# Phase A router: reordered output matmuls, transposes, logits and placement on the tensor engine, with the scalar engine's transpose copies moved to match

A Trainium2 kernel in raw Bass for eight cores, reviewed for correctness before it was run.

## The reference

~~~python
import numpy as np
import jax
import jax.numpy as jnp
def _softmax(x, axis=-1):
    return jax.nn.softmax(x, axis=axis)
def _gelu(x):
    return jax.nn.gelu(x, approximate=True)
def _silu(x):
    return jax.nn.silu(x)
def _sigmoid(x):
    return jax.nn.sigmoid(x)
def _layernorm(x, axis=-1, eps=1e-5):
    m = jnp.mean(x, axis=axis, keepdims=True)
    v = jnp.var(x, axis=axis, keepdims=True)
    return (x - m) / jnp.sqrt(v + eps)
def _scatter_add(tgt, idx, src, axis=0):
    return tgt.at[idx].add(src)
def _segment_sum(src, seg, n):
    return jax.ops.segment_sum(src, seg, n)
kernel_name = 'mk_hybrid_d1_jaxref_1024_26705f'
def setup_inputs(seed: int = 0):
    np.random.seed(seed)
    _w = jnp.asarray
    def _L0_attn_a_setup():
        import jax, jax.numpy as jnp
        import numpy as np
        B, L, D = (8, 4096, 1024)
        LN_EPS = 1e-05
        def _linear_attn(q, k, v):
            d = q.shape[-1]
            q = jax.nn.softmax(q, axis=-1) * d ** (-0.5)
            k = jax.nn.softmax(k, axis=-2)
            context = jnp.einsum('bld,ble->bde', k, v)
            return jnp.einsum('bld,bde->ble', q, context)
        def _layernorm(x, gamma, beta):
            mu = jnp.mean(x, axis=-1, keepdims=True)
            var = jnp.var(x, axis=-1, keepdims=True)
            return (x - mu) * jax.lax.rsqrt(var + LN_EPS) * gamma + beta
        key = jax.random.key(seed)
        ks = jax.random.split(key, 5)
        scale = 1.0 / np.sqrt(D)
        return {'x': jax.random.normal(ks[0], (B, L, D), dtype=jnp.float32), 'Wq': jax.random.normal(ks[1], (D, D), dtype=jnp.float32) * scale, 'Wk': jax.random.normal(ks[2], (D, D), dtype=jnp.float32) * scale, 'Wv': jax.random.normal(ks[3], (D, D), dtype=jnp.float32) * scale, 'Wo': jax.random.normal(ks[4], (D, D), dtype=jnp.float32) * scale, 'bo': jnp.zeros((D,), dtype=jnp.float32), 'gamma': jnp.ones((D,), dtype=jnp.float32), 'beta': jnp.zeros((D,), dtype=jnp.float32)}
    _L0_attn_a_in = _L0_attn_a_setup()
    def _L0_attn_b_setup():
        import jax, jax.numpy as jnp
        import numpy as np
        N_HEAD = 16
        D_MODEL = 1024
        HEAD_DIM = D_MODEL // N_HEAD
        LAMBDA_INIT = 0.8 - 0.6 * float(np.exp(-0.3 * 1))
        def _rms_norm(x):
            eps = jnp.finfo(x.dtype).eps
            return x * jax.lax.rsqrt(jnp.mean(jnp.square(x), axis=-1, keepdims=True) + eps)
        def _rotary_cos_sin(T, dim, base=10000.0):
            inv_freq = 1.0 / base ** (jnp.arange(0, dim, 2, dtype=jnp.float32) / dim)
            freqs = jnp.outer(jnp.arange(T, dtype=jnp.float32), inv_freq)
            return (jnp.cos(freqs), jnp.sin(freqs))
        def _apply_rotary(x, cos, sin):
            d = x.shape[-1] // 2
            c = cos[None, :, None, None, :]
            s = sin[None, :, None, None, :]
            x1, x2 = (x[..., :d], x[..., d:])
            return jnp.concatenate([x1 * c + x2 * s, -x1 * s + x2 * c], axis=-1)
        def _causal_attn(q, k, v, scale):
            T = q.shape[1]
            scores = jnp.einsum('bthd,bshd->bhts', q, k) * scale
            mask = jnp.tril(jnp.ones((T, T), dtype=bool))
            scores = jnp.where(mask, scores, -jnp.inf)
            w = jax.nn.softmax(scores, axis=-1)
            return jnp.einsum('bhts,bshd->bthd', w, v)
        key = jax.random.key(seed)
        ks = jax.random.split(key, 10)
        B, T, D = (1, 2048, D_MODEL)
        std = 0.02
        return {'x': jax.random.normal(ks[0], (B, T, D), jnp.float32), 'Wq': jax.random.normal(ks[1], (D, D), jnp.float32) * std, 'Wk': jax.random.normal(ks[2], (D, D), jnp.float32) * std, 'Wv': jax.random.normal(ks[3], (D, D), jnp.float32) * std, 'Wproj': jax.random.normal(ks[4], (D, D), jnp.float32) * std, 'lambda_q1': jax.random.normal(ks[5], (HEAD_DIM // 2,), jnp.float32) * 0.1, 'lambda_k1': jax.random.normal(ks[6], (HEAD_DIM // 2,), jnp.float32) * 0.1, 'lambda_q2': jax.random.normal(ks[7], (HEAD_DIM // 2,), jnp.float32) * 0.1, 'lambda_k2': jax.random.normal(ks[8], (HEAD_DIM // 2,), jnp.float32) * 0.1}
    _L0_attn_b_in = _L0_attn_b_setup()
    def _L0_ffn_setup():
        import jax, jax.numpy as jnp
        import numpy as np
        D_MODEL = 1024
        HIDDEN = int(4 * D_MODEL * 2 / 3)
        NUM_EXPERTS = 8
        TOP_K = 2
        B, T = (4, 4096)
        key = jax.random.key(seed)
        ks = jax.random.split(key, 10)
        s = 0.02
        return {'x': jax.random.normal(ks[0], (B, T, D_MODEL), dtype=jnp.float32), 'Wr': jax.random.normal(ks[1], (D_MODEL, NUM_EXPERTS), dtype=jnp.float32) * s, 'br': jnp.zeros((NUM_EXPERTS,), dtype=jnp.float32), 'W1': jax.random.normal(ks[2], (NUM_EXPERTS, D_MODEL, HIDDEN), dtype=jnp.float32) * s, 'b1': jnp.zeros((NUM_EXPERTS, HIDDEN), dtype=jnp.float32), 'W2': jax.random.normal(ks[3], (NUM_EXPERTS, D_MODEL, HIDDEN), dtype=jnp.float32) * s, 'b2': jnp.zeros((NUM_EXPERTS, HIDDEN), dtype=jnp.float32), 'W3': jax.random.normal(ks[4], (NUM_EXPERTS, HIDDEN, D_MODEL), dtype=jnp.float32) * s, 'b3': jnp.zeros((NUM_EXPERTS, D_MODEL), dtype=jnp.float32)}
    _L0_ffn_in = _L0_ffn_setup()
    _d = {
        "L0_attn_a_x": _L0_attn_a_in["x"],
        "L0_attn_a_Wq": _L0_attn_a_in["Wq"],
        "L0_attn_a_Wk": _L0_attn_a_in["Wk"],
        "L0_attn_a_Wv": _L0_attn_a_in["Wv"],
        "L0_attn_a_Wo": _L0_attn_a_in["Wo"],
        "L0_attn_a_bo": _L0_attn_a_in["bo"],
        "L0_attn_a_gamma": _L0_attn_a_in["gamma"],
        "L0_attn_a_beta": _L0_attn_a_in["beta"],
        "L0_attn_b_Wq": _L0_attn_b_in["Wq"],
        "L0_attn_b_Wk": _L0_attn_b_in["Wk"],
        "L0_attn_b_Wv": _L0_attn_b_in["Wv"],
        "L0_attn_b_Wproj": _L0_attn_b_in["Wproj"],
        "L0_attn_b_lambda_q1": _L0_attn_b_in["lambda_q1"],
        "L0_attn_b_lambda_k1": _L0_attn_b_in["lambda_k1"],
        "L0_attn_b_lambda_q2": _L0_attn_b_in["lambda_q2"],
        "L0_attn_b_lambda_k2": _L0_attn_b_in["lambda_k2"],
        "L0_ffn_Wr": _L0_ffn_in["Wr"],
        "L0_ffn_br": _L0_ffn_in["br"],
        "L0_ffn_W1": _L0_ffn_in["W1"],
        "L0_ffn_b1": _L0_ffn_in["b1"],
        "L0_ffn_W2": _L0_ffn_in["W2"],
        "L0_ffn_b2": _L0_ffn_in["b2"],
        "L0_ffn_W3": _L0_ffn_in["W3"],
        "L0_ffn_b3": _L0_ffn_in["b3"],
    }
    _x0 = _d["L0_attn_a_x"]
    _d["L0_attn_a_x"] = jax.random.normal(jax.random.fold_in(jax.random.key(seed), 1), (8, 2048, 1024), dtype=_x0.dtype)
    del _x0
    return _d
def reference(L0_attn_a_x, L0_attn_a_Wq, L0_attn_a_Wk, L0_attn_a_Wv, L0_attn_a_Wo, L0_attn_a_bo, L0_attn_a_gamma, L0_attn_a_beta, L0_attn_b_Wq, L0_attn_b_Wk, L0_attn_b_Wv, L0_attn_b_Wproj, L0_attn_b_lambda_q1, L0_attn_b_lambda_k1, L0_attn_b_lambda_q2, L0_attn_b_lambda_k2, L0_ffn_Wr, L0_ffn_br, L0_ffn_W1, L0_ffn_b1, L0_ffn_W2, L0_ffn_b2, L0_ffn_W3, L0_ffn_b3):
    def _L0_attn_a_ref(x, Wq, Wk, Wv, Wo, bo, gamma, beta):
        import jax, jax.numpy as jnp
        import numpy as np
        B, L, D = (8, 4096, 1024)
        LN_EPS = 1e-05
        def _linear_attn(q, k, v):
            d = q.shape[-1]
            q = jax.nn.softmax(q, axis=-1) * d ** (-0.5)
            k = jax.nn.softmax(k, axis=-2)
            context = jnp.einsum('bld,ble->bde', k, v)
            return jnp.einsum('bld,bde->ble', q, context)
        def _layernorm(x, gamma, beta):
            mu = jnp.mean(x, axis=-1, keepdims=True)
            var = jnp.var(x, axis=-1, keepdims=True)
            return (x - mu) * jax.lax.rsqrt(var + LN_EPS) * gamma + beta
        q = jnp.einsum('bld,de->ble', x, Wq)
        k = jnp.einsum('bld,de->ble', x, Wk)
        v = jnp.einsum('bld,de->ble', x, Wv)
        attn = _linear_attn(q, k, v)
        out = jnp.einsum('ble,ed->bld', attn, Wo) + bo
        return _layernorm(x + out, gamma, beta)
    def _L0_attn_b_ref(x, Wq, Wk, Wv, Wproj, lambda_q1, lambda_k1, lambda_q2, lambda_k2):
        import jax, jax.numpy as jnp
        import numpy as np
        N_HEAD = 16
        D_MODEL = 1024
        HEAD_DIM = D_MODEL // N_HEAD
        LAMBDA_INIT = 0.8 - 0.6 * float(np.exp(-0.3 * 1))
        def _rms_norm(x):
            eps = jnp.finfo(x.dtype).eps
            return x * jax.lax.rsqrt(jnp.mean(jnp.square(x), axis=-1, keepdims=True) + eps)
        def _rotary_cos_sin(T, dim, base=10000.0):
            inv_freq = 1.0 / base ** (jnp.arange(0, dim, 2, dtype=jnp.float32) / dim)
            freqs = jnp.outer(jnp.arange(T, dtype=jnp.float32), inv_freq)
            return (jnp.cos(freqs), jnp.sin(freqs))
        def _apply_rotary(x, cos, sin):
            d = x.shape[-1] // 2
            c = cos[None, :, None, None, :]
            s = sin[None, :, None, None, :]
            x1, x2 = (x[..., :d], x[..., d:])
            return jnp.concatenate([x1 * c + x2 * s, -x1 * s + x2 * c], axis=-1)
        def _causal_attn(q, k, v, scale):
            T = q.shape[1]
            scores = jnp.einsum('bthd,bshd->bhts', q, k) * scale
            mask = jnp.tril(jnp.ones((T, T), dtype=bool))
            scores = jnp.where(mask, scores, -jnp.inf)
            w = jax.nn.softmax(scores, axis=-1)
            return jnp.einsum('bhts,bshd->bthd', w, v)
        B, T, D = x.shape
        nh, hd = (N_HEAD, HEAD_DIM)
        q = (x @ Wq.T).reshape(B, T, 2, nh // 2, hd)
        k = (x @ Wk.T).reshape(B, T, 2, nh // 2, hd)
        v = (x @ Wv.T).reshape(B, T, nh // 2, 2 * hd)
        q, k = (_rms_norm(q), _rms_norm(k))
        cos, sin = _rotary_cos_sin(T, hd)
        q, k = (_apply_rotary(q, cos, sin), _apply_rotary(k, cos, sin))
        q1, q2 = (q[:, :, 0], q[:, :, 1])
        k1, k2 = (k[:, :, 0], k[:, :, 1])
        scale = 1.0 / jnp.sqrt(jnp.asarray(hd, x.dtype))
        y1 = _causal_attn(q1, k1, v, scale)
        y2 = _causal_attn(q2, k2, v, scale)
        lambda_1 = jnp.exp(jnp.sum(lambda_q1 * lambda_k1))
        lambda_2 = jnp.exp(jnp.sum(lambda_q2 * lambda_k2))
        lambda_full = lambda_1 - lambda_2 + LAMBDA_INIT
        y = (y1 - lambda_full * y2).reshape(B, T, D)
        return y @ Wproj.T
    def _L0_ffn_ref(x, Wr, br, W1, b1, W2, b2, W3, b3):
        import jax, jax.numpy as jnp
        import numpy as np
        D_MODEL = 1024
        HIDDEN = int(4 * D_MODEL * 2 / 3)
        NUM_EXPERTS = 8
        TOP_K = 2
        B, T = (4, 4096)
        logits = jnp.einsum('btd,de->bte', x, Wr) + br
        top_w, top_idx = jax.lax.top_k(logits, TOP_K)
        top_w = jax.nn.softmax(top_w, axis=-1)
        gate = jnp.sum(jax.nn.one_hot(top_idx, NUM_EXPERTS, dtype=x.dtype) * top_w[..., None], axis=-2)
        out = jnp.zeros_like(x)
        for e in range(NUM_EXPERTS):
            h = (x @ W1[e] + b1[e]) * jax.nn.silu(x @ W2[e] + b2[e])
            out = out + gate[..., e:e + 1] * (h @ W3[e] + b3[e])
        return out
    x = L0_attn_a_x
    x = x + _L0_attn_a_ref(_layernorm(x, axis=-1), L0_attn_a_Wq, L0_attn_a_Wk, L0_attn_a_Wv, L0_attn_a_Wo, L0_attn_a_bo, L0_attn_a_gamma, L0_attn_a_beta)
    x = x + _L0_ffn_ref(_layernorm(x, axis=-1), L0_ffn_Wr, L0_ffn_br, L0_ffn_W1, L0_ffn_b1, L0_ffn_W2, L0_ffn_b2, L0_ffn_W3, L0_ffn_b3)
    x = x + _L0_attn_b_ref(_layernorm(x, axis=-1), L0_attn_b_Wq, L0_attn_b_Wk, L0_attn_b_Wv, L0_attn_b_Wproj, L0_attn_b_lambda_q1, L0_attn_b_lambda_k1, L0_attn_b_lambda_q2, L0_attn_b_lambda_k2)
    x = x + _L0_ffn_ref(_layernorm(x, axis=-1), L0_ffn_Wr, L0_ffn_br, L0_ffn_W1, L0_ffn_b1, L0_ffn_W2, L0_ffn_b2, L0_ffn_W3, L0_ffn_b3)
    return x
~~~

## The kernel before

This version passed the check below.

Parts that the change does not touch are left out, as marked.

~~~python
import numpy as np
import ml_dtypes
import concourse.bass as bass
import concourse.mybir as mybir
from concourse.bass_utils import run_bass_kernel_spmd
F32 = mybir.dt.float32
BF16 = mybir.dt.bfloat16
U32 = mybir.dt.uint32
I32 = mybir.dt.int32
AF = mybir.ActivationFunctionType
ALU = mybir.AluOpType
AX = mybir.AxisListType
T = 2048
D = 1024
NLC = 16
NDK = 8
LT = 512
NLT = 4
H_RAW = 2730
HPAD = 2816
NHK = 22
NEXP = 8
LN_EPS = 1e-5
RMS_EPS = float(np.finfo(np.float32).eps)
LAMBDA_INIT = 0.8 - 0.6 * float(np.exp(-0.3 * 1))
NHEAD = 8
HD = 64
VDE = 129
PBF_COLS = 65536
PF_COLS = 18944
CAP = 560
TAIL = CAP - 512
REM = 42
NST = 5
REG = 2112
UNITS = 33
RING = 24
DUMP = 640
CONSTS = 10
XB = 5
XR = 4
X1 = 5
ZR = 3
GROUPS = ((0, 4), (4, 8), (8, 12), (12, 14), (14, 16))
NG = len(GROUPS)
EARLY = (tuple(range(12)), (0, 1, 2, 3, 4, 5) + tuple(range(12, 24)))
OVER_SEMS = ("o_arrive", "o_go", "o_done", "o_tab", "o_vec", "o_xg", "o_w3", "o_w12", "o_hmm", "o_yg", "o_sc0",
             "o_sc1", "o_sc2", "o_sc3", "o_xmm", "o_xtev", "o_sev", "o_hev", "o_ymm", "o_act", "o_dve")
B_WEIGHTS = ("bWq", "bWk", "bWv", "bWp")
class Lane:
    def __init__(self, eng, own):
        self.e = eng
        self.own = own
        self.n = 0
        self.reg = None
    def flag(self):
        if self.reg is None:
            self.reg = self.e.alloc_register("flag")
        return self.reg
# ... lines 60 to 102 left out
class Kernel:
    def __init__(self):
# ... lines 105 to 107 left out
        self.shared = [nc.alloc_semaphore(f"stage{k}") for k in range(52)]
        self.sems.update((name, nc.alloc_semaphore(name)) for name in OVER_SEMS)
        dt = {}
        dt["x"] = nc.dram_tensor("x", [T, D], F32, kind="ExternalInput").ap()
        for w in ("aWq", "aWk", "aWv", "aWo"):
            dt[w] = nc.dram_tensor(w, [D, D], F32, kind="ExternalInput").ap()
        for v in ("bo_b", "gamma_b", "beta_b"):
            dt[v] = nc.dram_tensor(v, [128, D], F32, kind="ExternalInput").ap()
        for w in B_WEIGHTS:
            dt[w] = nc.dram_tensor(w, [128, NDK * D], F32, kind="ExternalInput").ap()
        dt["lam"] = nc.dram_tensor("lam", [128, 128], F32, kind="ExternalInput").ap()
        dt["Wr"] = nc.dram_tensor("Wr", [D, NEXP], F32, kind="ExternalInput").ap()
        dt["br_b"] = nc.dram_tensor("br_b", [128, NEXP], F32, kind="ExternalInput").ap()
        dt["W12"] = nc.dram_tensor("W12", [NEXP, NHK, 128, 2048], F32, kind="ExternalInput").ap()
        dt["W3"] = nc.dram_tensor("W3", [NEXP, NHK // 2, 128, 2048], F32, kind="ExternalInput").ap()
        dt["b12"] = nc.dram_tensor("b12", [128, 2 * NEXP * NHK], F32, kind="ExternalInput").ap()
        dt["b12e"] = nc.dram_tensor("b12e", [NEXP, 128, 2 * NHK], F32, kind="ExternalInput").ap()
        dt["b3"] = nc.dram_tensor("b3", [128, NEXP * D // 128], F32, kind="ExternalInput").ap()
        dt["b3p"] = nc.dram_tensor("b3p", [3, NEXP, D], BF16, kind="Internal").ap()
        dt["triu"] = nc.dram_tensor("triu", [128, 128], BF16, kind="ExternalInput").ap()
        dt["ones_sq"] = nc.dram_tensor("ones_sq", [128, 128], BF16, kind="ExternalInput").ap()
        dt["ident"] = nc.dram_tensor("ident", [128, 128], BF16, kind="ExternalInput").ap()
        dt["tri8"] = nc.dram_tensor("tri8", [128, 64], F32, kind="ExternalInput").ap()
        dt["ebase"] = nc.dram_tensor("ebase", [128, NEXP], F32, kind="ExternalInput").ap()
        dt["row_init"] = nc.dram_tensor("row_init", [128, 2 * NLC * 4], U32, kind="ExternalInput").ap()
        dt["slot_init"] = nc.dram_tensor("slot_init", [NEXP * REG, 4], U32, kind="ExternalInput").ap()
        dt["zrows"] = nc.dram_tensor("zrows", [DUMP, D], F32, kind="ExternalInput").ap()
        dt["over"] = nc.dram_tensor("over", [NEXP, 3], I32, kind="Internal").ap()
        dt["slots"] = nc.dram_tensor("slots", [NEXP * REG, 4], U32, kind="Internal").ap()
        dt["cos_t"] = nc.dram_tensor("cos_t", [T, HD], F32, kind="ExternalInput").ap()
        dt["sin_t"] = nc.dram_tensor("sin_t", [T, HD], F32, kind="ExternalInput").ap()
        dt["bmask"] = nc.dram_tensor("bmask", [128, 3], F32, kind="ExternalInput").ap()
        dt["tri"] = nc.dram_tensor("tri", [128, 128], BF16, kind="ExternalInput").ap()
        dt["y"] = nc.dram_tensor("y", [T + DUMP, D], F32, kind="ExternalOutput").ap()
        dt["xspill"] = nc.dram_tensor("xspill", [T + DUMP, D], F32, kind="Internal").ap()
        dt["nspill"] = nc.dram_tensor("nspill", [T, D], BF16, kind="Internal").ap()
        self.dt = dt
        self.pbf = nc.alloc_sbuf_tensor("pbf", [128, PBF_COLS], BF16)
        self.pf = nc.alloc_sbuf_tensor("pf", [128, PF_COLS], F32)
        self.stat = nc.alloc_sbuf_tensor("stat", [128, 256], F32)
        self.b12_sb = nc.alloc_sbuf_tensor("b12_sb", [128, 2 * NEXP * NHK], F32)
        self.br_sb = nc.alloc_sbuf_tensor("br_sb", [128, NEXP], F32)
        self.triu = nc.alloc_sbuf_tensor("triu_sb", [128, 128], BF16)
        self.ones_sq = nc.alloc_sbuf_tensor("ones_sq_sb", [128, 128], BF16)
        self.ident = nc.alloc_sbuf_tensor("ident_sb", [128, 128], BF16)
        self.tri8 = nc.alloc_sbuf_tensor("tri8_sb", [128, 64], F32)
        self.ebase = nc.alloc_sbuf_tensor("ebase_sb", [128, NEXP], F32)
        self.wr_bf = nc.alloc_sbuf_tensor("wr_bf", [128, NDK * 8], BF16)
        self.over = nc.alloc_sbuf_tensor("over_sb", [128, NEXP * 3], I32)
        self.anyover = nc.alloc_sbuf_tensor("anyover", [128, 1], I32)
        self.rowsrc = nc.alloc_sbuf_tensor("rowsrc", [128, 2 * NLC * 4], U32)
        self.b3 = nc.alloc_sbuf_tensor("b3_sb", [128, NEXP * D // 128], F32)
        self.b3p = nc.alloc_sbuf_tensor("b3p_sb", [128, 3 * NEXP * D // 128], BF16)
        self.layer = 0
        self.lam_sb = nc.alloc_sbuf_tensor("lam_sb", [128, 128], F32)
        self.tri_sb = nc.alloc_sbuf_tensor("tri_sb", [128, 128], BF16)
        self.lam_col = nc.alloc_sbuf_tensor("lam_col", [128, 1], F32)
        self.epst = nc.alloc_sbuf_tensor("epst", [128, 4], F32)
        self.P = [nc.alloc_psum_tensor(f"P{i}", [128, 1024], F32) for i in range(4)]
    def s(self, name):
        if name not in self.sems:
# ... lines 169 to 172 left out
            else:
                self.sems[name] = self.nc.alloc_semaphore(name)
# ... lines 175 to 177 left out
    def meet(self, lane):
# ... lines 179 to 181 left out
        e.nop().then_inc(s("bar"), 1)
        if lane.own is s("own_pool"):
            e.wait_ge(s("bar"), 5)
            block = range(self.shared[0].num, self.shared[-1].num + 1)
# ... lines 186 to 195 left out
    def r_buffers(self):
        second = self.pbf[:, 6 * 2048:8 * 2048].bitcast(F32)
        self.R = [Route(self.pbf[:, 21 * 2048:22 * 2048].bitcast(F32)), Route(second[:, 8 * VDE:2048])]
        self.ev2 = second[:, 0:8 * VDE]
    def group_end(self, t):
        ends = [hi - 1 for lo, hi in GROUPS]
        return ends.index(t) if t in ends else None
    def r_init(self, v, f):
        e, r = v.e, self.R[f]
# ... lines 205 to 208 left out
    def r_turn(self, e, bank, src):
        for k in range(NDK):
            m = e.transpose(bank.bitcast(BF16)[:, k * 128:k * 128 + 128], src[:, k * 128:k * 128 + 128], self.ident[:])
        m.then_inc(self.s("r_tm"), 1)
    def r_logits(self, e, f, t, bank, xT):
        s = self.s
        if t == 0:
# ... lines 216 to 218 left out
        if f * NLC + t >= 1:
            e.wait_ge(s("r_lg"), f * NLC + t)
        if t >= 2 and self.group_end(t - 2) is not None:
            e.wait_ge(s("r_idx"), f * NG + self.group_end(t - 2) + 1)
        for dk in range(NDK):
            m = e.matmul(bank[:, 0:8], xT[:, dk * 128:dk * 128 + 128], self.wr_bf[:, dk * 8:dk * 8 + 8],
                         start=(dk == 0), stop=(dk == NDK - 1))
        m.then_inc(s("r_lm"), 1)
    def r_place(self, e, f, g, bank):
        s, r = self.s, self.R[f]
        lo, hi = GROUPS[g]
        n = hi - lo + (hi == NLC)
        out = bank[:, 64:64 + n * 8]
        e.wait_ge(s("r_k"), f * NG + g + 1)
        e.matmul(out, self.triu[:], r.sel[:, 0:n * 8], start=True, stop=False)
        m = e.matmul(out.rearrange("p (t e) -> p t e", e=8), self.ones_sq[:],
# ... lines 235 to 240 left out
    def r_take(self, v, f, t, bank):
# ... lines 242 to 245 left out
        e.wait_ge(s("r_lm"), f * NLC + t + 1)
        e.tensor_tensor(r.lg[:, j * 8:j * 8 + 8], bank[:, 0:8], self.br_sb[:], ALU.add).then_inc(s("r_lg"), 1)
    def r_rank(self, v, f, g):
        e, s, r = v.e, self.s, self.R[f]
# ... lines 250 to 259 left out
        kv = r.kv[:, 0:2 * n * 8].rearrange("p (c t) -> p c t", c=2)
        e.wait_ge(s("r_lg"), f * NLC + hi)
        v.did(e.tensor_tensor(level, others, mine, ALU.is_equal))
        v.did(e.tensor_tensor(above, others, mine, ALU.is_gt))
        v.did(v.go().tensor_tensor(level, level, before, ALU.mult))
        v.did(v.go().tensor_tensor(above, above, level, ALU.add))
        v.did(v.go().reduce_sum(r.rank[:, 0:n * 8], above.rearrange("p t e f -> p (t e) f"), axis=AX.X))
        v.go().tensor_scalar(r.sel[:, 0:n * 8], r.rank[:, 0:n * 8], 1.5, None, ALU.is_lt).then_inc(s("r_k"), 1)
        v.did(e.tensor_tensor(k, r.rank[:, 0:n * 8].unsqueeze(1).broadcast_to([128, 2, n * 8]),
                              r.zeroone[:].unsqueeze(2).broadcast_to([128, 2, n * 8]), ALU.is_equal))
# ... lines 270 to 272 left out
    def r_exp(self, e, f, g):
        s, r, n = self.s, self.R[f], GROUPS[g][1] - GROUPS[g][0]
        e.wait_ge(s("r_dd"), f * NG + g + 1)
        e.activation(r.e12[:, 0:n], r.dd[:, 0:n], AF.Exp, scale=-1.0).then_inc(s("r_ex"), 1)
    def r_slot(self, v, f, g, bank):
# ... lines 278 to 282 left out
        kv = r.kv[:, 0:2 * n * 8].rearrange("p (c t) -> p c t", c=2)
        e.wait_ge(s("r_ex"), f * NG + g + 1)
        v.did(v.go().tensor_scalar(r.w1d[:, 0:n], r.e12[:, 0:n], 1.0, None, ALU.add))
        v.did(v.go().reciprocal(gate[:, 0], r.w1d[:, 0:n]))
        v.did(v.go().tensor_tensor(gate[:, 1], r.e12[:, 0:n], gate[:, 0], ALU.mult))
        e.wait_ge(s("r_pm"), f * NG + g + 1)
        v.did(e.tensor_tensor(r.slotv[:, 0:n * 8].rearrange("p (t e) -> p t e", t=n),
                              bank[:, 64:64 + n * 8].rearrange("p (t e) -> p t e", t=n),
                              self.ebase[:].unsqueeze(1).broadcast_to([128, n, 8]), ALU.add))
        if hi == NLC:
            count = bank[:, 64 + n * 8:72 + n * 8]
            over = self.over.rearrange("p (e c) -> p e c", c=3)
            for c in range(3):
                v.did(e.tensor_scalar(over[:, :, c], count, CAP + 512 * c + 0.5, None, ALU.is_gt))
            v.did(e.reduce_max(r.most[:], count, axis=AX.X))
        v.did(v.go().tensor_tensor(kv, k, r.slotv[:, 0:n * 8].unsqueeze(1).broadcast_to([128, 2, n * 8]), ALU.mult))
# ... lines 299 to 301 left out
        if hi == NLC:
            v.go().tensor_scalar(self.anyover[:], r.most[:], CAP + 0.5, None, ALU.is_gt).then_inc(s("r_over"), 1)
            return
        v.did(e.reduce_sum(r.csum[:], r.sel[:, 0:n * 8].rearrange("p (t e) -> p e t", e=8), axis=AX.X))
        v.did(v.go().tensor_tensor(r.carry[:], r.carry[:], r.csum[:], ALU.add))
        if g == NG - 2:
            last = NLC - GROUPS[-1][0]
            v.did(v.go().memset(r.sel[:, last * 8:last * 8 + 8], 0.0))
    def r_vector(self, v, f, t, bank):
        self.r_take(v, f, t, bank)
        if t >= 1 and self.group_end(t - 1) is not None:
            self.r_slot(v, f, self.group_end(t - 1), bank)
        if self.group_end(t) is not None:
            self.r_rank(v, f, self.group_end(t))
        if t == NLC - 1:
            self.r_slot(v, f, NG - 1, bank)
    def r_scatter(self, e, f, lc):
        s, r = self.s, self.R[f]
        g = next(g for g, (lo, hi) in enumerate(GROUPS) if lo <= lc < hi)
        e.wait_ge(s("r_idx"), f * NG + g + 1)
        if lc == 0:
            e.wait_ge(s("f_slot0"), 16 * (f + 1))
        for c in range(2):
            k = c * NLC + lc
            e.indirect_dma_start(
                out=self.dt["slots"][:], out_offset=bass.IndirectOffsetOnAxis(ap=r.idx[:, k:k + 1], axis=0),
                in_=self.rowsrc[:, k * 4:k * 4 + 4], in_offset=None).then_inc(s("f_rows"), 16)
    def a_buffers(self):
        c = Carver(self.pbf)
# ... lines 331 to 351 left out
        self.M = xnT[:, 0:4 * D].bitcast(BF16)
        self.a_xT = self.eq
        late = self.wv[:, 4 * D:8 * D].bitcast(F32)
        self.a_z = [xnT[:, 4 * D:5 * D], xnT[:, 5 * D:6 * D], late[:, 0:D]]
# ... lines 356 to 500 left out
    def a_tensor(self, e):
# ... lines 502 to 531 left out
            elif i == 8:
                e.wait_ge(s("a_kTe"), 16)
            if i < 4:
                e.wait_ge(s("a_kexp"), 14 if i < 2 else 16)
            else:
                e.wait_ge(s("a_ge"), i - 3)
            for l in range(NLC):
                m = e.matmul(self.bank4(i), self.a_xn[:, l * D + jb * 128:l * D + jb * 128 + 128],
                             self.ek[:, l * D + h * 512:l * D + h * 512 + 512], start=(l == 0), stop=(l == NLC - 1))
            m.then_inc(s("a_gmm"), 1)
            if i < 2:
                self.a_tensor_ek(e, 14 + i)
        for i in range(16):
            h, ev = divmod(i, 8)
            if i == 0:
                e.wait_ge(s("a_wv"), 16)
                e.wait_ge(s("a_ge"), 13)
            if i < 4:
                e.wait_ge(s("a_ge"), i + 13)
            else:
                e.wait_ge(s("a_ce"), i - 3)
            for j in range(NDK):
                m = e.matmul(self.bank4(i), self.wv[:, j * D + ev * 128:j * D + ev * 128 + 128],
                             self.G[:, j * D + h * 512:j * D + h * 512 + 512], start=(j == 0), stop=(j == NDK - 1))
            m.then_inc(s("a_cmm"), 1)
            if i == 8:
                e.wait_ge(s("a_zp"), 1)
                for t in range(NLC):
                    m = e.transpose(P[2].bitcast(BF16)[0:6, t * 128:t * 128 + 128], self.zparts[:, t, 0:6], self.ident[:])
                m.then_inc(s("a_zTm"), 1)
        for i in range(16):
            dk, h = divmod(i, 2)
            if i == 0:
                e.wait_ge(s("a_wo"), 16)
            if i < 4:
                e.wait_ge(s("a_ce"), i + 13)
            else:
                e.wait_ge(s("a_me"), i - 3)
                if i == 8:
                    e.wait_ge(s("a_ce"), 16)
            for ev in range(NDK):
                m = e.matmul(self.bank4(i), self.ctx[:, ev * D + dk * 128:ev * D + dk * 128 + 128],
                             self.wo[:, ev * D + h * 512:ev * D + h * 512 + 512], start=(ev == 0), stop=(ev == NDK - 1))
            m.then_inc(s("a_mmm"), 1)
        route_t, route_l = P[1][:, 0:512], P[1][:, 512:1024]
        for i in range(NLC + 3):
            if i < NLC:
                self.a_tensor_out(e, i)
            t = i - 3
            if t < 0:
                continue
            if t >= 1 and self.group_end(t - 1) is not None:
                self.r_place(e, 0, self.group_end(t - 1), route_l)
            e.wait_ge(s("a_xn2"), t + 1)
            if t >= 1:
                e.wait_ge(s("r_te"), t)
            self.r_turn(e, route_t, self.a_xnb[t % 2])
            self.r_logits(e, 0, t, route_l, self.a_xT[t % 2])
        self.r_place(e, 0, NG - 1, route_l)
    def a_tensor_out(self, e, t):
        s = self.s
        if t == 0:
            e.wait_ge(s("a_me"), 16)
            e.wait_ge(s("a_zTe"), 1)
            e.wait_ge(s("a_bo"), 1)
        if t >= 3:
            e.wait_ge(s("a_z"), t - 2)
        for h in range(2):
            bank = self.a_out(t)[:, h * 512:h * 512 + 512]
            for dk in range(NDK):
                e.matmul(bank, self.eqT[:, t * D + dk * 128:t * D + dk * 128 + 128],
                         self.M[:, dk * D + h * 512:dk * D + h * 512 + 512], start=(dk == 0), stop=False)
            m = e.matmul(bank, self.zT[0:6, t * 128:t * 128 + 128], self.bo_parts[0:6, h * 512:h * 512 + 512],
                         start=False, stop=True)
        m.then_inc(s("a_omm"), 1)
    def a_out(self, t):
        return self.P[(2, 3, 0)[t % 3]]
    def a_scalar_rstd(self, a, t):
        e, s, r = a.e, self.s, self.rstds[:, t:t + 1]
        e.wait_ge(s("a_var"), t + 1)
        n = a.did(e.activation(r, self.a_mv[:, 2 * t + 1:2 * t + 2], AF.Ln, bias=self.epst[:, 0:1]))
        a.after(n)
        e.activation(r, r, AF.Exp, scale=-0.5).then_inc(s("a_rstd"), 1)
    def a_scalar_x(self, e, t):
        s = self.s
        e.wait_ge(s("a_xTm"), t + 1)
        e.activation(self.a_xnT.rearrange("p (k t) -> p k t", k=NDK)[:, :, t * 128:(t + 1) * 128],
                     self.a_bank(t)[0].rearrange("p (k t) -> p k t", k=NDK), AF.Copy).then_inc(s("a_xTe"), 1)
    def a_scalar_post(self, a, t):
        e, s, b = a.e, self.s, t % 2
        e.wait_ge(s("a_nv"), t + 1)
        n = a.did(e.activation(self.xrs[b], self.xvar[b], AF.Ln, bias=self.epst[:, 0:1], scale=-1.0))
        a.after(n)
        n = a.did(e.activation(self.xrs[b], self.xrs[b], AF.Exp, scale=-0.5))
        a.after(n)
        n = a.did(e.activation(self.nmr2[b], self.sx[b][:, 0:1], AF.Copy, scale=self.xrs[b]))
        if t >= 2:
            e.wait_ge(s(f"na{b}"), 16 * (t // 2))
            e.wait_ge(s("r_tm"), t - 1)
        a.after(n)
        e.activation(self.a_xnb[b][:], self.xb[t % X1][:], AF.Identity, scale=self.xrs[b],
                     bias=self.nmr2[b]).then_inc(s("a_xn2"), 1)
    def a_scalar_turned(self, e, t):
        s = self.s
        e.wait_ge(s("r_tm"), t + 1)
        if t >= 2:
            e.wait_ge(s("r_lm"), t - 1)
        e.activation(self.a_xT[t % 2][:], self.P[1][:, 0:512].bitcast(BF16), AF.Copy).then_inc(s("r_te"), 1)
    def a_scalar(self, a):
        e, s, P = a.e, self.s, self.P
        e.wait_ge(s("init"), 1)
        for t in range(3):
            self.a_scalar_rstd(a, t)
        self.a_scalar_x(e, 0)
        for t in range(NLC + 2):
            if t >= 2:
                e.wait_ge(s("a_eTm"), t - 1)
                e.activation(self.eqT[:, (t - 2) * D:(t - 1) * D], self.a_bank(t - 2)[1], AF.Copy).then_inc(s("a_eTe"), 1)
            if t + 1 < NLC:
                self.a_scalar_x(e, t + 1)
            if 1 <= t <= NLC:
                e.wait_ge(s("a_qmax"), t)
                if t >= 3:
                    e.wait_ge(s("a_eTm"), t - 2)
                e.activation(self.eq[(t - 1) % 2][:], P[(t - 1) % 2][:], AF.Exp, bias=self.nqm[:, t - 1:t],
                             accum_out=self.zq[:, t - 1:t]).then_inc(s("a_qexp"), 1)
            if t + 3 < NLC:
                self.a_scalar_rstd(a, t + 3)
        for i in range(16):
            b, h = divmod(i, 2)
            e.wait_ge(s("a_kmax"), b + 1)
            if i >= 4:
                e.wait_ge(s("a_kTm"), i - 3)
            e.activation(self.ekT[b % 2][:, h * 1024:h * 1024 + 1024], P[i % 3][:], AF.Exp, bias=self.nkm[:, b:b + 1],
                         accum_out=self.zk[:, i:i + 1]).then_inc(s("a_kexp"), 1)
        for i in range(16):
            h, jb = divmod(i, 8)
            e.wait_ge(s("a_gmm"), i + 1)
            e.activation(self.G[:, jb * D + h * 512:jb * D + h * 512 + 512], self.bank4(i), AF.Copy).then_inc(s("a_ge"), 1)
        for i in range(16):
            h, ev = divmod(i, 8)
            e.wait_ge(s("a_cmm"), i + 1)
            e.activation(self.ctx[:, ev * D + h * 512:ev * D + h * 512 + 512], self.bank4(i), AF.Copy).then_inc(s("a_ce"), 1)
        e.wait_ge(s("a_zTm"), 1)
        e.wait_ge(s("a_bo"), 1)
        e.activation(self.zT[0:6, :], P[2].bitcast(BF16)[0:6, :], AF.Copy).then_inc(s("a_zTe"), 1)
        for t in range(NLC):
            b = t % 2
            e.wait_ge(s("a_var2"), t + 1)
            n = a.did(e.activation(self.zrs[b], self.zmv[b][:, 1:2], AF.Ln, bias=self.epsz[:, t:t + 1]))
            a.after(n)
            e.activation(self.zrs[b], self.zrs[b], AF.Exp, scale=-0.5).then_inc(s("a_rstd2"), 1)
            if t >= 1:
                self.a_scalar_post(a, t - 1)
            if t >= 4 and self.group_end(t - 4) is not None:
                self.r_exp(e, 0, self.group_end(t - 4))
            if t >= 2:
                self.a_scalar_turned(e, t - 2)
            e.wait_ge(s("a_x1"), t + 1)
            n = a.did(e.activation(self.a_z[t % ZR][:], self.xb[t % X1][:], AF.Copy, scale=-1.0 / D,
                                   accum_out=self.sx[b][:, 0:1]))
            a.after(n)
            e.activation(self.a_z[t % ZR][:], self.xb[t % X1][:], AF.Square, scale=D ** -0.5,
                         accum_out=self.sx[b][:, 1:2]).then_inc(s("a_ss"), 1)
        self.a_scalar_post(a, NLC - 1)
        self.a_scalar_turned(e, NLC - 2)
        self.r_exp(e, 0, NG - 2)
        self.a_scalar_turned(e, NLC - 1)
        self.r_exp(e, 0, NG - 1)
    def a_vector_stats(self, v, t):
        e, s = v.e, self.s
        e.wait_ge(s(f"a_in{t % XB}"), 16 * (t // XB + 1))
        if t >= 1:
            e.wait_ge(s("a_var"), t)
        x = self.a_x[t % XB]
        v.did(e.bn_stats(self.a_bn[:, 0:6], x[:, 0:512]))
        n = v.did(e.bn_stats(self.a_bn[:, 6:12], x[:, 512:1024]))
        v.after(n)
        e.bn_aggr(self.a_mv[:, 2 * t:2 * t + 2], self.a_bn[:]).then_inc(s("a_var"), 1)
    def a_vector_norm(self, e, t):
        s = self.s
        e.wait_ge(s("a_rstd"), t + 1)
        e.tensor_scalar(self.a_xn[:, t * D:(t + 1) * D], self.a_x[t % XB][:], self.a_mv[:, 2 * t:2 * t + 1],
                        self.rstds[:, t:t + 1], ALU.subtract, ALU.mult).then_inc(s("a_xn"), 1)
    def a_vector_ek(self, e, i):
        s, (b, h) = self.s, divmod(i, 2)
        e.wait_ge(s("a_kTm"), i + 1)
        e.tensor_copy(self.ek.rearrange("p (t c) -> p t c", t=NLC)[:, h * 8:h * 8 + 8, b * 128:b * 128 + 128],
                      self.a_half(h).rearrange("p (t c) -> p t c", t=8)).then_inc(s("a_kTe"), 1)
    def a_vector(self, v):
        e, s, P = v.e, self.s, self.P
        v.did(e.memset(self.epst[:, 0:1], LN_EPS))
        v.did(e.memset(self.epst[:, 1:2], RMS_EPS))
        v.did(e.memset(self.epst[:, 2:3], float(np.log(0.125))))
        e.memset(self.epst[:, 3:4], 0.0).then_inc(s("init"), 1)
        for t in range(3):
            self.a_vector_stats(v, t)
        self.a_vector_norm(e, 0)
        self.a_vector_norm(e, 1)
        for t in range(NLC + 1):
            if t >= 1:
                e.wait_ge(s("a_qmm"), t)
                e.reduce_max(self.nqm[:, t - 1:t], P[(t - 1) % 2][:], axis=AX.X, negate=True).then_inc(s("a_qmax"), 1)
            if t + 2 < NLC:
                self.a_vector_norm(e, t + 2)
            if t + 3 < NLC:
                self.a_vector_stats(v, t + 3)
        for i in range(16):
            b, h = divmod(i, 2)
            e.wait_ge(s("a_kmm"), i + 1)
# ... lines 742 to 755 left out
        for i in range(16):
            dk, h = divmod(i, 2)
            e.wait_ge(s("a_mmm"), i + 1)
            e.tensor_scalar(self.M[:, dk * D + h * 512:dk * D + h * 512 + 512], self.bank4(i), self.rzk[:, dk:dk + 1],
                            None, ALU.mult).then_inc(s("a_me"), 1)
        self.r_init(v, 0)
        for t in range(NLC + 3):
# ... lines 763 to 768 left out
    def a_vector_bias(self, v):
# ... lines 770 to 783 left out
        v.did(v.go().tensor_tensor(self.bo[:], self.bo[:], b2[:], ALU.subtract))
        v.did(v.go().tensor_scalar(self.bo_parts[:], self.bo[:], self.bmask[:, 2:3], None, ALU.mult))
        v.did(v.go().scalar_tensor_tensor(self.bo_parts[:], b2[:], self.bmask[:, 1:2], self.bo_parts[:], ALU.mult, ALU.add))
        v.go().scalar_tensor_tensor(self.bo_parts[:], b1[:], self.bmask[:, 0:1], self.bo_parts[:], ALU.mult,
# ... lines 788 to 790 left out
        z = self.zparts
        v.did(e.tensor_scalar(self.zq[:], self.zq[:], 32.0, None, ALU.mult))
        v.did(v.go().tensor_tensor(self.cz[:], self.zq[:], self.rstds[:], ALU.mult))
        v.did(v.go().reciprocal(self.cz[:], self.cz[:]))
# ... lines 795 to 893 left out
    def f_gather(self, e, f, ex):
# ... lines 895 to 900 left out
        for i in range(NST):
            rows = 128 if i < NST - 1 else TAIL
            e.indirect_dma_start(
                out=self.xg[0:rows, i * 1024:(i + 1) * 1024], out_offset=None, in_=self.dt["nspill"][:],
                in_offset=bass.IndirectOffsetOnAxis(ap=self.tab[ex % 2][0:rows, i * 4:i * 4 + 1], axis=0),
            ).then_inc(s(f"f_xg{i}"), 16)
    def f_scatter(self, e, f, ex, i, dst):
        s, n = self.s, f * NEXP + ex
        rows = 128 if i < NST - 1 else TAIL
        e.wait_ge(s("f_yg"), NST * n + i + 1)
        if i == 0 and ex > 0:
            for k in range(NST):
                e.wait_ge(s(f"f_sc{k}"), 16 * n)
        e.indirect_dma_start(
            out=dst[:], out_offset=bass.IndirectOffsetOnAxis(ap=self.tab[ex % 2][0:rows, i * 4 + 1:i * 4 + 2], axis=0),
            in_=self.ys[i][0:rows, :], in_offset=None, compute_op=ALU.add,
        ).then_inc(s(f"f_sc{i}"), 16)
    def f_pool(self, g, f, dst):
# ... lines 919 to 922 left out
        for j in range(RING):
            if j not in EARLY[f]:
                self.f_unit(e, f, j)
        self.f_rest(e, f * NEXP)
# ... lines 927 to 929 left out
        for j in range(RING, NEXP * UNITS + RING):
            ex, i = divmod(j - RING, UNITS)
            if i == 1 and ex > 0:
                self.f_scatter(e, f, ex - 1, NST - 1, dst)
                if ex < NEXP:
                    self.f_rest(e, f * NEXP + ex)
            if i == 4 and ex + 1 < NEXP:
                self.f_gather(e, f, ex + 1)
            if i == NHK:
                for k in range(NST - 1):
                    self.f_scatter(e, f, ex, k, dst)
            if j < NEXP * UNITS:
                self.f_unit(e, f, j)
            if f == 0 and j == NEXP * UNITS:
                flag = self.load_flag(g)
                with e.If_cmp(flag, 0, "IS_EQ"):
# ... lines 946 to 971 left out
    def f_out(self, e, n, tt):
# ... lines 973 to 977 left out
        for hk in range(NHK):
# ... lines 979 to 982 left out
            if tt == 0:
                e.wait_ge(s("f_hev"), NHK * n + hk + 1)
            if tt == 0 and hk % 2 == 0:
                e.wait_ge(s(f"f_w{slot}"), count)
            elif tt == 0 and hk == NHK - 1:
                e.wait_ge(s("f_w3r"), 32 * (n + 1))
            for h in range(2):
                lo = 64 * h if tt == NST - 1 else 0
                m = e.matmul(bank[lo:lo + rows, h * 512:h * 512 + 512],
                             self.hT[0:k, hk * CAP + tt * 128:hk * CAP + tt * 128 + rows],
                             w3[0:k, h * 512:h * 512 + 512], start=(hk == 0), stop=(hk == NHK - 1))
            if tt == NST - 1 and hk % 2 == 1 and hk < NHK - 1:
                m.then_inc(s("f_wfree"), 1)
        m.then_inc(s("f_ymm"), 1)
    def f_tensor(self, e, f, lane):
# ... lines 998 to 1000 left out
        for ex in range(NEXP):
            n = f * NEXP + ex
            for hk in range(NHK):
# ... lines 1004 to 1006 left out
                if hk == 0:
                    e.wait_ge(s("f_xtev"), NST * (n + 1))
                if hk == 0 and ex > 0:
                    e.wait_ge(s("f_yg"), NST * n - 2)
                if hk == 1 and n > 0:
                    e.wait_ge(s("f_yg"), NST * n)
                if hk >= 2:
                    e.wait_ge(s("f_hev"), NHK * n + hk - 1)
                if hk == NHK - 1:
                    self.f_hidden_rest(e, P[1], self.ring[slot], CAP // 2).then_inc(s("f_hmm"), 1)
                    continue
                for w, bank in ((0, a), (1, b)):
                    for dk in range(NDK):
# ... lines 1020 to 1026 left out
            for tt in range(NST):
                if tt < 3 and not last:
                    for i in ((0, 1), (2, 3), (4,))[tt]:
                        self.f_turn(e, n + 1, i)
# ... lines 1031 to 1062 left out
    def f_scalar(self, a, f):
# ... lines 1064 to 1067 left out
        for ex in range(NEXP):
# ... lines 1069 to 1079 left out
            for tt in range(NST):
                if tt < 3 and ex < NEXP - 1:
                    for i in ((0, 1), (2, 3), (4,))[tt]:
                        self.f_turn_out(a, n + 1, i)
# ... lines 1084 to 1123 left out
    def o_pool(self, e, ex, c, dst):
# ... lines 1125 to 1133 left out
        for i in range(4):
            e.indirect_dma_start(
                out=self.xg[:, i * 1024:(i + 1) * 1024], out_offset=None, in_=dt["nspill"][:],
                in_offset=bass.IndirectOffsetOnAxis(ap=self.tabo[:, i * 4:i * 4 + 1], axis=0),
            ).then_inc(s("o_xg"), 16)
# ... lines 1139 to 1143 left out
        for i in range(4):
            e.wait_ge(s("o_yg"), i + 1)
            e.indirect_dma_start(
                out=dst[:], out_offset=bass.IndirectOffsetOnAxis(ap=self.tabo[:, i * 4 + 1:i * 4 + 2], axis=0),
                in_=self.ys[i % 2][:], in_offset=None, compute_op=ALU.add).then_inc(s(f"o_sc{i}"), 16)
        for i in range(4):
            e.wait_ge(s(f"o_sc{i}"), 16)
# ... lines 1151 to 1155 left out
    def o_tensor(self, e):
# ... lines 1157 to 1167 left out
        for hk in range(NHK):
# ... lines 1169 to 1172 left out
            if hk == NHK - 1:
# ... lines 1174 to 1176 left out
                m.then_inc(s("o_hmm"), 1)
                continue
            for w in range(2):
                for dk in range(NDK):
# ... lines 1181 to 1342 left out
    def b_pool(self, g):
# ... lines 1344 to 1362 left out
        for sg, qt, hp, m_, kt in self.b_steps():
            if kt < 4 * qt + 3:
                continue
            self.b_pool_unit(g, qt, hp, m_)
            if qt >= 2 and hp < 2:
                self.r_scatter(e, 1, (qt - 2) * 4 + hp * 2 + m_)
            if qt < NLT - 1:
                continue
            e.wait_ge(s("b_smm"), sg + 1)
            for j in (12 + hp, 20 + hp) if m_ == 0 else (16 + hp,):
# ... lines 1373 to 1378 left out
    def b_pool_unit(self, g, qt, hp, m_):
# ... lines 1380 to 1384 left out
        if m_ == 0:
# ... lines 1386 to 1388 left out
            return
        if hp == 0 and qt >= 2:
            e.wait_ge(s("b_yTm"), 4 * (qt - 1))
        n = g.did(e.tensor_tensor(ev, ev, rz[:].unsqueeze(2).broadcast_to([128, 8, 128]), ALU.mult))
# ... lines 1393 to 1432 left out
    def b_values(self, e, sg, qt, hp, m_, kt):
# ... lines 1434 to 1437 left out
        for k in range(2 * j0, 8):
            j, a = divmod(k, 2)
            if kt == 0 and u > 0 and k % 3 == 0:
                e.wait_ge(s(f"b_ac{k // 3}"), u)
            m = e.matmul(self.acc(k), self.E[sg % 4][:, a * 512 + j * 128:a * 512 + j * 128 + 128],
                         self.vx[:, (kt * 8 + hp * 2 + a) * VDE:(kt * 8 + hp * 2 + a + 1) * VDE],
                         start=(kt == 0 and k % 3 == 0), stop=(kt == 4 * qt + j), skip_group_check=True)
        m.then_inc(s("b_pv"), 1)
    def b_out_bank(self, n, h):
        return self.P[3][:, 512:1024] if n < 12 else self.P[n % 2][:, h * 512:h * 512 + 512]
    def b_tensor_turn(self, e, n):
        s = self.s
        e.wait_ge(s("b_nrm"), (n // 4 + 1) * 8)
        if n >= 1:
            e.wait_ge(s("b_yTe"), n)
            e.wait_ge(s("r_lg"), NLC + min(n, 12))
            if n <= 12 and n % 4 == 0:
                e.wait_ge(s("r_idx"), NG + n // 4)
        self.b_turn(e, self.P[3][:, 512:1024].bitcast(BF16),
                    self.yb[n // 4 % 2][:, n % 4 * 1024:n % 4 * 1024 + 1024]).then_inc(s("b_yTm"), 1)
    def b_tensor_out(self, e, n, h):
        s = self.s
        e.wait_ge(s("b_yTe"), n + 1)
        if n == 0 and h == 0:
            e.wait_ge(s("b_wp"), 64)
        if n < 12 and h == 1:
            e.wait_ge(s("b_oe"), 2 * n + 1)
        if n in (12, 13) and h == 0:
            e.wait_ge(s("b_exp"), 320)
        if n >= 14 and h == 0:
            e.wait_ge(s("b_oe"), 2 * n - 2)
        for ik in range(NDK):
# ... lines 1470 to 1473 left out
    def b_tensor(self, e):
# ... lines 1475 to 1507 left out
        for sg, qt, hp, m_, kt in steps:
# ... lines 1509 to 1511 left out
            for name, n in self.b_late(qt, hp, m_, kt):
# ... lines 1513 to 1519 left out
                elif name == "logits":
                    self.r_logits(e, 1, n, P[3][:, 512:1024], self.yT[n % 2])
                elif name == "place":
                    self.r_place(e, 1, n, P[3][:, 512:1024])
# ... lines 1524 to 1687 left out
    def b_vector_norm(self, v, t):
# ... lines 1689 to 1695 left out
        v.after(n)
        e.tensor_scalar(self.nmean[b], self.mv[b][:, 0:1], -1.0, None, ALU.mult).then_inc(s("b_var"), 1)
    def b_vector_rotate(self, e, bank, t, aa, bb):
        shape = [128, 16, 2, 32]
# ... lines 1700 to 1789 left out
    def b_vector_unit(self, v, sg, qt, hp, m_, bank):
# ... lines 1791 to 1805 left out
        else:
            n = v.did(e.reciprocal(rz[:], sums))
            v.after(n)
            e.tensor_scalar(rz[:], rz[:], self.lam_col[:], None, ALU.mult).then_inc(s("b_rz"), 1)
    def b_vector_yT(self, e, n):
        s = self.s
# ... lines 1812 to 1900 left out
def _pack_inputs(inputs, T, ncores=8):
    f32 = np.float32
    x = np.ascontiguousarray(np.asarray(inputs["L0_attn_a_x"], dtype=f32)[:, :T])
    B = x.shape[0]
# ... lines 1905 to 1990 left out
~~~

## The change

The tail of phase A overlaps the output projection with routing: each normalised tile is transposed, copied out of PSUM, multiplied by the router weights, and placed into expert slots by group. The new order issues four output tiles first. It then runs the logits of tile `t - 1` just before the transpose of tile `t`, with a further output tile after each transpose of tiles 0 to 11, so the tensor engine need not wait there at once for the copy of the tile it has just transposed. The scalar engine copies each of the transposed tiles 0 to 12 one trip later, and tile 13 behind the loop. Placement of the second-to-last group moves behind the last transpose.

~~~diff
--- before.py
+++ after.py
@@ -573,21 +573,24 @@
                 m = e.matmul(self.bank4(i), self.ctx[:, ev * D + dk * 128:ev * D + dk * 128 + 128],
                              self.wo[:, ev * D + h * 512:ev * D + h * 512 + 512], start=(ev == 0), stop=(ev == NDK - 1))
             m.then_inc(s("a_mmm"), 1)
         route_t, route_l = P[1][:, 0:512], P[1][:, 512:1024]
-        for i in range(NLC + 3):
-            if i < NLC:
-                self.a_tensor_out(e, i)
-            t = i - 3
-            if t < 0:
-                continue
-            if t >= 1 and self.group_end(t - 1) is not None:
-                self.r_place(e, 0, self.group_end(t - 1), route_l)
+        for t in range(4):
+            self.a_tensor_out(e, t)
+        for t in range(NLC):
+            if 2 <= t < NLC - 1 and self.group_end(t - 2) is not None:
+                self.r_place(e, 0, self.group_end(t - 2), route_l)
+            if t >= 1:
+                self.r_logits(e, 0, t - 1, route_l, self.a_xT[(t - 1) % 2])
             e.wait_ge(s("a_xn2"), t + 1)
             if t >= 1:
                 e.wait_ge(s("r_te"), t)
             self.r_turn(e, route_t, self.a_xnb[t % 2])
-            self.r_logits(e, 0, t, route_l, self.a_xT[t % 2])
+            if t + 4 < NLC:
+                self.a_tensor_out(e, t + 4)
+        e.wait_ge(s("r_lg"), NLC - 1)
+        self.r_place(e, 0, NG - 2, route_l)
+        self.r_logits(e, 0, NLC - 1, route_l, self.a_xT[(NLC - 1) % 2])
         self.r_place(e, 0, NG - 1, route_l)
     def a_tensor_out(self, e, t):
         s = self.s
         if t == 0:
@@ -684,16 +687,17 @@
             if t >= 1:
                 self.a_scalar_post(a, t - 1)
             if t >= 4 and self.group_end(t - 4) is not None:
                 self.r_exp(e, 0, self.group_end(t - 4))
-            if t >= 2:
-                self.a_scalar_turned(e, t - 2)
+            if t >= 3:
+                self.a_scalar_turned(e, t - 3)
             e.wait_ge(s("a_x1"), t + 1)
             n = a.did(e.activation(self.a_z[t % ZR][:], self.xb[t % X1][:], AF.Copy, scale=-1.0 / D,
                                    accum_out=self.sx[b][:, 0:1]))
             a.after(n)
             e.activation(self.a_z[t % ZR][:], self.xb[t % X1][:], AF.Square, scale=D ** -0.5,
                          accum_out=self.sx[b][:, 1:2]).then_inc(s("a_ss"), 1)
+        self.a_scalar_turned(e, NLC - 3)
         self.a_scalar_post(a, NLC - 1)
         self.a_scalar_turned(e, NLC - 2)
         self.r_exp(e, 0, NG - 2)
         self.a_scalar_turned(e, NLC - 1)
~~~

## The check

The check is the build for the chip, then a run in the instruction-level simulator with its race detector on. The run must end, and the outputs must be finite and agree with the reference within bounds. The ways it can end:

A. it passes
B. a data race: two accesses to the same memory (SBUF, PSUM or DRAM) that nothing orders, a PSUM bank conflict among them
C. a semaphore race: a wait that different increments can meet, or an increment or clear that is not ordered with a wait and can change what the wait sees
D. deadlock or hang: instructions wait on each other for ever, whether the build finds the cycle, the simulator stops, or the run times out
E. NaN or inf turns up in an output or on the way
F. wrong values: finite, but they differ from the reference by more than the check allows
G. a read of memory that was never written or still holds another tile's data, or an access out of bounds
H. the build refuses the kernel: no space, an operand or instruction that the hardware rules do not allow, or a check of the builder such as low-precision accumulation
I. the chip stops the program with an error

## The review, before the run

**Deadlock, scalar against vector (most doubtful).** `a_scalar_turned(e, t - 3)` now follows the waits of scalar trip t: `a_var2 >= t+1`, and `a_nv >= t` inside `a_scalar_post(a, t-1)`. The vector loop body is hidden. Its `range(NLC + 3)` implies `r_vector(t-3)` in trip t, which now needs that later copy.
- If `r_vector(t-3)` came before the statistics of t or the `a_nv` work of t-1, the engines would wait on each other.
- The old version rules this out. In vector trip 7, `r_vector(4)` runs `r_slot(0)`, which waits for `r_ex >= 1`.
- That increment came from `r_exp(0)` in scalar trip 7, after the same `a_var2` and `a_nv` waits. The old version passed, so the vector order must be safe. Trips 11 and 15 repeat the argument.

**Deadlock, tensor engine.** `a_tensor_out(t)` now ends trip t-4.
- It sits behind logits(t-5), which needs `r_te >= t-4` from scalar trip t-2 and `r_lg >= t-5` from vector trip t-3.
- It also sits behind turn(t-4), which needs post(t-4) from scalar trip t-3. All of these precede vector trip t.
- logits(t-3) follows out(t+1), whose `a_z >= t-1` is met by vector trip t-2.
- Group ends are 3, 7, 11, 13, 15. Places 0, 1 and 2 fall at tensor trips 5, 9 and 13, each before logits(4), (8) and (12) as before. Their `r_k` comes from the rank of the previous tile.

**Tail.**
- Scalar order is turned(12), turned(13), post(15), turned(14), r_exp(3), turned(15), r_exp(4). post(15) needs `r_tm >= 14`, and turn(13) needs only `r_te >= 13`.
- logits(13) needs `r_idx >= 3`, from slot(2) in `r_vector(12)`.
- logits(14) now precedes place(3). `e.wait_ge(s("r_lg"), NLC - 1)` is met by take(14), which `r_vector(14)` runs before slot(3), so slot(3)'s wait on `r_pm >= 4` does not block it.
- logits(15) needs `r_idx >= 4`. Place(3) is already issued and r_exp(3) precedes turned(15), so there is no cycle.

**Logits bank, `P[1][:, 512:1024]`.**
- take(t) is protected from logits(t+1) by `r_lg >= t+1`.
- Slot reads of group g are protected from logits(end+2) by `r_idx >= g+1`.
- Place(3) could now overwrite the bank while take(14) reads it. The added wait for 15 closes that.
- Place uses columns from 64 and logits 0:8. `start=True` clears written bits, not data, as the Trainium skill's "PSUM — Partial Sum Buffer" states. No accumulation group is open across another.

**Transpose bank, `P[1][:, 0:512]`.** turn(t) waits `r_te >= t`. It is a different 2 KiB bank from the logits, so scalar reads there do not meet logits writes.

**SBUF reuse.**
- `a_xnb`: post(t) waits `r_tm >= t-1`.
- `a_xT`: turned(t) waits `r_lm >= t-1`, so logits(t-2) is finished.
- logits(t) must wait for `r_te >= t+1` in its hidden lines. The old version called it straight after turn(t) and needed the same wait.
- `sel`: slot(3) clears columns 16:24 after `r_pm >= 4`, and rank(4) follows on the same engine.

**Output banks.** The three-bank rotation keeps `a_z >= t-2`. Moving out(3) into the prologue bypasses nothing, since `a_tensor_out` carries its own wait.

**Counts.** Sixteen outputs (4 + 12), 16 turns, 16 logits (15 + 1), five places, 16 turned copies (13 + 3) and five exps. No target or increment is lost.

**Indirect ordering.** `r_tm` and `r_lm` imply at least as much earlier tensor work as before. `a_omm` now implies one tile less of logits, but no visible code relies on that. Hidden weight loads could.

**Numerics and shapes.** Operands and arithmetic are unchanged.

Least trusted: the unseen vector loop against the later `a_scalar_turned`.

Chances: A 88%, B 4%, C 1%, D 4%, E 0.5%, F 1%, G 1%, H 0.4%, I 0.1%.
Forecast: A.

## The result

The version passed the check. It also gave the right result on a Trainium2 chip.

## An earlier try

An earlier version of this change failed with a data race:

~~~text
PsumBankConflict: PSUM bank conflict (core 0): DVE READ(P1) and the earlier PE WRITE(P1) both use PSUM bank 3, partitions 0-31, and nothing orders them: the earlier instruction is PE instruction #1978 and engine DVE is only synchronized with PE instructions through #1967. Two engines may not access one 2048-byte PSUM bank within the same 32-partition quadrant at the same time, reads included and whether or not their bytes overlap (here partitions 0-127 on PE and 0-127 on DVE): the bank is one single-ported RAM per partition and the hardware does not arbitrate. On trn2 the NEFF runs to completion and NRT reports TRAINIUM_NC_ERROR_TYPE_PSUM_COLLISION (NRT_EXEC_COMPLETED_WITH_ERR, code 1004), a colliding read can return corrupted data and a colliding Activation or DVE write is mostly dropped; measured for every pairing of a PE write, an Activation read or write and a DVE read or write in one block, clean across quadrants and across banks. Order the two with a semaphore wait, or put them on different banks. (neuron-cc's scheduler fences such pairs, in a pass concourse does not run; Tile serializes the accesses to each PSUM bank.)
[cut]
~~~

From that version to this one:

~~~diff
--- before.py
+++ after.py
@@ -581,18 +581,19 @@
                 self.r_place(e, 0, self.group_end(t - 2), route_l)
             if t >= 1:
                 self.r_logits(e, 0, t - 1, route_l, self.a_xT[(t - 1) % 2])
             e.wait_ge(s("a_xn2"), t + 1)
             if t >= 1:
                 e.wait_ge(s("r_te"), t)
             self.r_turn(e, route_t, self.a_xnb[t % 2])
             if t + 4 < NLC:
                 self.a_tensor_out(e, t + 4)
+        e.wait_ge(s("r_lg"), NLC - 1)
         self.r_place(e, 0, NG - 2, route_l)
         self.r_logits(e, 0, NLC - 1, route_l, self.a_xT[(NLC - 1) % 2])
         self.r_place(e, 0, NG - 1, route_l)
     def a_tensor_out(self, e, t):
         s = self.s
         if t == 0:
             e.wait_ge(s("a_me"), 16)
             e.wait_ge(s("a_zTe"), 1)
             e.wait_ge(s("a_bo"), 1)
~~~

## Which parts matter

Each of these was run through the same check:

- the change without its part at lines 577 to 584 (from `for i in range(NLC + 3):`) of the kernel before: deadlocked ("DeadlockException: Deadlock detected! / simulate(): machine quiescent with 5 timeline(s) still parked — deadlock: /   core 0 I-128: parked on SemWait { wait: SyncWait { sync_type: semaphore, id: 116, ant_name: Some("stage16"), wait_mode: sem_ge_imm, wait_value: Some(5), wait_reg: None }, receive_overhead_ns: 0 }")
- the change without its part at lines 688 to 689 (from `if t >= 2:`) of the kernel before: failed with a data race ("RaceCondition: Single-core race (core 0) / WRITE(pbf) without proper synchronization with prior op READ(pbf) which is PE instruction #1944, but this WRITE is only synchronized with PE instructions through #1943. / Prior Instruction I-2659 :  PE Matmult out=[dt.float32@P1_set+512:[[1024, 128], [1, 8]]] in=[dt.bfloat16@wr_bf_set:[[64, 128], [1, 8]], dt.bfloat16@pbf_set+27648:[[65536, 128], [1, 128]]] start_tensor_calc=True stop_tensor_calc=False tile_size=(128, 128) tile_position=(0, 0) ")

## Why

**Logits bank at the tail.** This is the riskiest place, and the earlier try decides it.
- `r_place(e, 0, NG - 2, route_l)` now stands behind `r_logits` of tile 14. Its own wait on `r_k` asks only for `r_rank` of group 3, which needs `r_lg` at 14, that is, tiles 0 to 13.
- `r_take` of tile 14 may still be reading `bank[:, 0:8]` in the same bank. `r_logits` of tile 15 already waits for `r_lg` at 15, so only the placement was unprotected.
- The earlier try lacked only `e.wait_ge(s("r_lg"), NLC - 1)` and failed with a vector read against a tensor write in bank 3. With the line, the check passes.
- In the old loop, and for groups 0 to 2 in the new one, a placement precedes the logits of the tile after its group. The wait on `r_k` then covers the `r_take` of every tile whose logits were issued ahead of it.

The instruction numbers agree if only matmuls and transposes are numbered. Trips 12 to 15 issue no output tile, and trips 14 and 15 place nothing. If `#1967` ends the logits of tile 14, those are #1960–1967, the transposes of tile 14 #1952–1959, and the logits of tile 13 #1944–1951. The transposes of tile 15 then end at #1975. `#1978` is the third instruction after that, which fits a placement whose last lines are left out.

**The value 15.** Both slips below were not run.
- With 14 the wait adds nothing to `r_k`, and the race returns.
- With 16 the tensor engine stops ahead of the logits of tile 15, and `r_take` of tile 15 cannot run before those logits.
- In `r_vector` of tile 14, `r_take` comes before `r_slot` of group 3. In the other order `r_slot` would wait on `r_pm` for the placement, which waits for that `r_take`.

**Scalar engine, one trip later.**
- In trip t, `a_scalar_post(a, t - 1)` stands ahead of `a_scalar_turned(e, t - 3)` and waits for `r_tm` at t − 2, the transpose of tile t − 3. That transpose waits for `r_te` at t − 3, whose last copy, tile t − 4, lies in scalar trip t − 1.
- One more trip of delay would put that copy behind the waiting `a_scalar_post`, a cycle (not run).
- `r_exp` of groups 0 to 2, each ending at some tile end, now stands ahead of the copy of tile end + 1; group 3 keeps its old order. That holds only if `r_dd` does not depend on `r_take` of tile end + 1. Its increment is in left-out lines, and the pass shows that it does not.

**Buffers.** `a_xT` is guarded by `r_lm` at t − 1, `route_t` by `r_te` at t, and `a_out` by `a_z` at t − 2: the first and the last within their own functions, the `r_te` wait in the loop of `a_tensor`. A placement and a tile's logits are each issued whole on the tensor engine before the next group in that bank.

**The runs with a part left out.** Both leave the change half applied.
- Without lines 577 to 584, the old loop head stays and the only `r_logits` call of `a_tensor` lies behind the loop. The copy of tile 2 waits for `r_lm` at 1, and the transpose of tile 3 waits for that copy and stands ahead of that call. No later than there, everything stops. The printed wait on `stage16` cannot be tied to a line shown.
- Without lines 688 to 689, the loop copies tiles 0 to 13, and `self.a_scalar_turned(e, NLC - 3)` copies tile 13 again. That second copy waits for `r_tm` at 14, which by the count above ends at #1943. It overwrites what the logits of tile 13, starting at #1944, read: the reported pair.

**Not settled.** The whole new tensor order with the whole old scalar order was not run, nor the reverse. The runs do not show that the scalar delay is needed, or what it gains in time.

## On a chip

The version gave the right result on a Trainium2 chip, so its correctness there is shown by that run; its time is not. A simulator pass alone would leave open any effect the simulator does not model. For the bank conflict of the earlier try, the tool text and the Trainium skill's page "PSUM — Partial Sum Buffer" both say that the hardware raises an error and does not arbitrate.

## The review in hindsight

The forecast was right. The deciding step was "Place(3) could now overwrite the bank while take(14) reads it. The added wait for 15 closes that." The earlier try failed with a conflict in that bank, and that one line cured it. The tail bullet that `r_vector(14)` runs take(14) before slot(3) also showed why the new wait makes no cycle.

Two steps were thin. The review uses `r_exp(0)` in scalar trip 7 to argue about vector order, but does not ask what it means that `r_exp(0)` now stands ahead of the copy of tile 4 and no longer only ahead of tile 5. The source of `r_dd` had to be checked or marked as unseen. It also lists "`a_xnb`: post(t) waits `r_tm >= t-1`" as buffer reuse. The same wait limits how late the copy may come; the review worked it as a deadlock question only for the tail.

One sentence was wrong, without harm here: "`r_tm` and `r_lm` imply at least as much earlier tensor work as before." The transposes of tiles 4, 8 and 12 no longer follow the placements of groups 0 to 2, and the logits of tile 14 no longer follow the placement of group 3. The vector engine's reader of a placement, `r_slot`, waits for `r_pm` itself.

## What to carry to other kernels

When an operation on a shared PSUM bank moves past another one, ask again which readers its old wait covered: a wait that implied "all earlier reads are done" may now miss exactly the one it was moved past, even if the columns differ. Check the peeled last trips separately, because an ordering that holds in the loop body can be lost there. When a copy is delayed by a trip, follow every wait standing ahead of it in the same stream and make sure none needs that copy. A run with half of a coupled change removed may fail for the mixture, so read what the mixture does before taking it as proof that the part was needed.
